# A change to a kernel

A Trainium2 kernel in raw Bass. Each change is traced through the code before it is run; then its result is given, and at the end why.

## The inputs

From the reference program:

~~~python
kernel_name = 'mk_macaron_d1_jaxref_r8_d97eaf'
_drawn_inputs = setup_inputs
def setup_inputs(seed: int=0):
    np.random.seed(seed)
    _w = jnp.asarray
    def _L0_attn_setup():
        import jax, jax.numpy as jnp
        import numpy as np
        HIDDEN = 128
        TILE = 128
        key = jax.random.key(seed)
        ks = jax.random.split(key, 9)
        B, S, D = (2, 512, HIDDEN)
        s = 1.0 / np.sqrt(D)
        return {'batch': jax.random.normal(ks[0], (B, S, D), jnp.float32), 'Wq': jax.random.normal(ks[1], (D, D), jnp.float32) * s, 'bq': jax.random.normal(ks[2], (D,), jnp.float32) * 0.01, 'Wk': jax.random.normal(ks[3], (D, D), jnp.float32) * s, 'bk': jax.random.normal(ks[4], (D,), jnp.float32) * 0.01, 'Wv': jax.random.normal(ks[5], (D, D), jnp.float32) * s, 'bv': jax.random.normal(ks[6], (D,), jnp.float32) * 0.01, 'Wo': jax.random.normal(ks[7], (D, D), jnp.float32) * s, 'bo': jax.random.normal(ks[8], (D,), jnp.float32) * 0.01}
    _L0_attn_in = _L0_attn_setup()
    def _L0_ffn_setup():
        import jax, jax.numpy as jnp
        import numpy as np
        TOP_K = 2
        E = 8
        D = 128
        F = 256
        B, S = (2, 128)
        key = jax.random.key(seed)
        ks = jax.random.split(key, 8)
        sc = 0.02
        return {'x_bsD': jax.random.normal(ks[0], (B, S, D), dtype=jnp.float32), 'router_DE': jax.random.normal(ks[1], (D, E), dtype=jnp.float32) * sc, 'w_in_shared_FD': jax.random.normal(ks[2], (F, D), dtype=jnp.float32) * sc, 'w_out_shared_DF': jax.random.normal(ks[3], (D, F), dtype=jnp.float32) * sc, 'w_swiglu_FD': jax.random.normal(ks[4], (F, D), dtype=jnp.float32) * sc, 'w_in_eDF': jax.random.normal(ks[5], (E, D, F), dtype=jnp.float32) * sc, 'w_swiglu_eDF': jax.random.normal(ks[6], (E, D, F), dtype=jnp.float32) * sc, 'w_out_eFD': jax.random.normal(ks[7], (E, F, D), dtype=jnp.float32) * sc}
    _L0_ffn_in = _L0_ffn_setup()
    _d = {'L0_attn_batch': _L0_attn_in['batch'], 'L0_attn_Wq': _L0_attn_in['Wq'], 'L0_attn_bq': _L0_attn_in['bq'], 'L0_attn_Wk': _L0_attn_in['Wk'], 'L0_attn_bk': _L0_attn_in['bk'], 'L0_attn_Wv': _L0_attn_in['Wv'], 'L0_attn_bv': _L0_attn_in['bv'], 'L0_attn_Wo': _L0_attn_in['Wo'], 'L0_attn_bo': _L0_attn_in['bo'], 'L0_ffn_router_DE': _L0_ffn_in['router_DE'], 'L0_ffn_w_in_shared_FD': _L0_ffn_in['w_in_shared_FD'], 'L0_ffn_w_out_shared_DF': _L0_ffn_in['w_out_shared_DF'], 'L0_ffn_w_swiglu_FD': _L0_ffn_in['w_swiglu_FD'], 'L0_ffn_w_in_eDF': _L0_ffn_in['w_in_eDF'], 'L0_ffn_w_swiglu_eDF': _L0_ffn_in['w_swiglu_eDF'], 'L0_ffn_w_out_eFD': _L0_ffn_in['w_out_eFD']}
    _x0 = _d['L0_attn_batch']
    _d['L0_attn_batch'] = jax.random.normal(jax.random.fold_in(jax.random.key(seed), 1), (16, 512, 128), dtype=_x0.dtype)
    del _x0
    return _d
def setup_inputs(seed=0):
    import zlib
    import numpy as np
    out = dict(_drawn_inputs(seed))
    spreads = {}
    factors = {'L0_attn_bq': 8.0,
     'L0_attn_bk': 8.0,
     'L0_attn_bv': 5.242,
     'L0_attn_bo': 5.433,
     'L0_ffn_router_DE': 8.0,
     'L0_ffn_w_in_shared_FD': 6.836,
     'L0_ffn_w_out_shared_DF': 6.76,
     'L0_ffn_w_swiglu_FD': 6.826,
     'L0_ffn_w_in_eDF': 8.0,
     'L0_ffn_w_swiglu_eDF': 8.0,
     'L0_ffn_w_out_eFD': 8.0}
    for name, (base, spread) in spreads.items():
        noise = np.random.default_rng([zlib.crc32(name.encode()), seed]).standard_normal(out[name].shape)
        drawn = base * np.exp(spread * noise) if base else spread * noise
        out[name] = jnp.asarray(drawn.astype(out[name].dtype))
    for name, factor in factors.items():
        out[name] = (out[name] * factor).astype(out[name].dtype)
    return out
~~~

## The kernel

This version passes the check below. Parts that the changes do not touch are left out, as marked.

~~~python
from contextlib import ExitStack
import concourse.bass as bass
from concourse import mybir
F32 = mybir.dt.float32
F32R = mybir.dt.float32r
BF16 = mybir.dt.bfloat16
I32 = mybir.dt.int32
U32 = mybir.dt.uint32
ACT = mybir.ActivationFunctionType
ALU = mybir.AluOpType
AXX = mybir.AxisListType.X
P = 128
BT = 4
# ... lines 14 to 16 left out
class Steps:
# ... lines 18 to 27 left out
    def mark(self):
        return self.last or (self.sem, self.base + self.n)
    def settle(self):
        self.eng.wait_ge(*self.mark())
    def enter(self, turn, per_turn):
        self.before = self.base + self.n
        self.base, self.n = self.before + turn * per_turn, 0
    def leave(self, turns, per_turn):
        assert self.n == per_turn, f"steps in a turn of the loop: {self.n}, not {per_turn}"
        self.base, self.n = self.before + turns * per_turn, 0
class At:
    def __init__(self, i, buf, uses, total):
        self.i, self.buf, self.uses = i, buf, uses
        self.live = not isinstance(i, int) or 0 <= i < total
def rolled(eng, total, ahead, behind, body, steps=None, per_turn=0, n=2, peel=2):
    first = -(-(behind + peel) // n) * n
    turns = (total - ahead - first) // n
    def peeled(i):
        body(lambda k: At(i + k, (i + k) % n, (i + k) // n, total))
    for i in range(-ahead, first):
        peeled(i)
    with eng.Fori(0, turns) as r:
        if steps:
            steps.enter(r, per_turn)
        for u in range(n):
            body(lambda k: At(first + r * n + (u + k), (first + u + k) % n, r + (first + u + k) // n, total))
        if steps:
            steps.leave(turns, per_turn)
    for i in range(first + turns * n, total + behind):
        peeled(i)
def due(count):
    return not isinstance(count, int) or count > 0
def macaron(nc, batch, wq, bq, wk, bk, wv, bv, wo, bo, router, w_in_sh, w_out_sh, w_sw_sh,
            w_in_e, w_sw_e, w_out_e, out):
    B, S, D = batch.shape
    E, _, F = w_in_e.shape
    N = B * S
    T = N // P
    NB = T // BT
    W = BT * P
    G = S // P
# ... lines 69 to 83 left out
    with ExitStack() as ctx:
# ... lines 85 to 90 left out
        bank = [ctx.enter_context(nc.psum_tensor(f"bank{i}", [P, 512], F32)) for i in range(8)]
# ... lines 92 to 98 left out
        SHH = sb("SHH", [P, 2 * F], F32R)
        SHL = sb("SHL", [P, 2 * F], F32R)
        WOS = sb("WOS", [P, FC, D])
        WT4 = sb("WT4", [P, 4, D])
        RT = sb("RT", [P, E])
        bq_s = sb("bq_s", [P, 1])
        bk_s = sb("bk_s", [P, 1])
        bias_row = sb("bias_row", [1, 2, D])
        one_row = sb("one_row", [1, P])
        ident = sb("ident", [P, P])
        before = sb("before", [P, P], BF16)
# ... lines 110 to 142 left out
        GATE = sb("GATE", [P, 2, BT, TOPK])
# ... lines 144 to 162 left out
        SHH_T = view(FC * W, FC, W)
# ... lines 164 to 166 left out
        KT = view(1536, W)
        PT = view(2048, 2, W)
        OT = view(3072, W)
# ... lines 170 to 173 left out
        H = sb("H", [P, 2, F])
        HT = sb("HT", [P, 2, F])
        Y2 = sb("Y2", [P, 2, TOPK, BT, D])
        big = sb("big", [P, 2, BT, W])
        V = sb("V", [P, 2, G, D])
# ... lines 179 to 181 left out
        R2 = sb("R2", [P, BT, G])
        R3 = sb("R3", [P, BT, 1])
        R4 = sb("R4", [P, BT, 1])
        vec = sem("vector_steps")
        act_s = sem("scalar_steps")
        pool_s = sem("pool_steps")
        k = dict((n, sem(n)) for n in (
            "weights_loaded small_loaded prep_transposed prep_read consts table_done pads_written "
            "stats_done std_done normed xt_turned xt_copied xt_split scored topped tanh_done picked ranked "
            "rank_read gate_done pay0 pay1 placed up0 up1 silu0 silu1 hid0 hid1 down shared_added "
            "xs_turned xs_high xs_low e_up e_silu e_hid e_turned e_copied e_down e_out "
            "a_stats a_std a_normed a_turned a_copied q_made k_made v_made q_ready k_ready v_ready "
            "s_made m_ready probs_ready scaled t_even t_odd c_even c_odd av_made ot_ready proj_made updated "
            "carried_s carried_y kept_split r_stats r_std combined stored_y summed").split())
# ... lines 196 to 208 left out
        def x_block(b):
            return X[:, ds(BT * b.i, BT), :] if not isinstance(b.i, int) else X[:, BT * b.i:BT * b.i + BT, :]
        def cut(buf, at, size):
            return buf[:, at:at + size] if isinstance(at, int) else buf[:, ds(at, size)]
        def cols(buf, b):
            return cut(buf, BT * b.i, BT)
        def tile_of(buf, t):
            return buf[:, t:t + 1, :] if isinstance(t, int) else buf[:, ds(t, 1), :]
        def chunk(ap, j):
            return ap[:, j * P:(j + 1) * P]
# ... lines 219 to 223 left out
        with nc.Block() as block:
# ... lines 225 to 237 left out
            def _(act):
# ... lines 239 to 247 left out
                act.dma_start(bk_s[:, :], bk.rearrange("(d a) -> d a", a=1)).then_inc(small, 16)
                act.dma_start(bias_row[:, 0, :], bv.rearrange("(a d) -> a d", a=1)).then_inc(small, 16)
                act.dma_start(bias_row[:, 1, :], bo.rearrange("(a d) -> a d", a=1)).then_inc(small, 16)
                act.wait_ge(small, 12 * 16)
                act.activation(bq_s[:, :], bq_s[:, :], ACT.Copy, scale=SCALE).then_inc(act_s, 1)
            @block.gpsimd
            def _(pool):
                st = Steps(pool, pool_s)
                for m, v in ((ident, 0.0), (before, 1.0), (ones, 1.0), (one_row, 1.0), (eps_c, EPS), (spare_p, 0.0), (pad_rows, 0.0),
# ... lines 257 to 270 left out
                st.settle()
                st.did(pool.tensor_copy(tile_no[:, :], tile_i[:, :]))
                st.did(pool.tensor_copy(expert_no[:, :], ints[:, E:2 * E]))
                pool.wait_ge(k["consts"], 1)
                st.settle()
                st.did(pool.iota(ints[:, 0:E], pattern=[[CAP, E]], base=0, channel_multiplier=0))
                st.settle()
                st.did(pool.tensor_copy(region[:, :], ints[:, 0:E]))
                st.did(pool.tensor_copy(next_row[:, :], ints[:, 0:E]))
                st.settle()
                st.did(pool.iota(ints[:, 0:1], pattern=[[0, 1]], base=0, channel_multiplier=1))
                st.settle()
                st.did(pool.tensor_copy(part_no[:, :], ints[:, 0:1]))
                st.settle()
                pool.wait_ge(k["pads_written"], 16)
                st.did(pool.iota(ints[:, 0:E], pattern=[[P, E]], base=PADS, channel_multiplier=1))
                st.settle()
                st.did(pool.tensor_copy(pad_rows[:, :, D:D + 1].bitcast(I32), ints[:, 0:E].unsqueeze(2)))
                st.settle()
            @block.tensor
            def _(pe):
                pe.wait_ge(k["small_loaded"], 12 * 16)
                pe.wait_ge(pool_s, 12)
                for c in range(4):
                    pe.transpose(chunk(bank[0], c), wst[:, c, :], ident[:, :])
                for n in range(4):
                    pe.transpose(chunk(bank[1], n), XN[:, 0, n, :], ident[:, :])
                for c in range(FC):
                    mm = pe.transpose(chunk(bank[2], c), wst[:, 4 + c, :], ident[:, :])
                mm.then_inc(k["prep_transposed"], 1)
            @block.vector
            def _(dve):
                st = Steps(dve, vec)
                dve.wait_ge(k["prep_transposed"], 1)
                st.did(dve.tensor_copy(SHT, bank[0][:, :]))
                st.did(dve.tensor_copy(WT4[:, :, :].rearrange("p n d -> p (n d)"), bank[1][:, :]))
                st.did(dve.tensor_copy(WOS[:, :, :].rearrange("p n d -> p (n d)"), bank[2][:, 0:F]))
                st.settle()
                st.did(dve.tensor_copy(SHH[:, :], SHT))
                dve.wait_ge(k["weights_loaded"], 48)
                st.did(dve.tensor_copy(WEH[:, :], stage))
                st.settle()
                st.did(dve.tensor_tensor(SHL[:, :], SHT, SHH[:, :].bitcast(F32), ALU.subtract))
                st.did(dve.tensor_tensor(WEL[:, :], stage, WEH[:, :].bitcast(F32), ALU.subtract))
                st.settle()
                vec_at.append(st.n)
        def xt_bank(done):
            return bank[3 if done else 0]
        def pe_route(pe, b, done):
            n = done + b.i
            pe.wait_ge(k["normed"], n + 1)
# ... lines 322 to 328 stand in the diff
        def pe_score(pe, b, done):
            n = done + b.i
            pe.wait_ge(k["xt_copied"], n + 1)
            if due(n):
                pe.wait_ge(k["rank_read"], n)
            for j in range(BT):
                mm = pe.matmul(bank[1][:, j * E:(j + 1) * E], XT32[:, b.buf, j * P:(j + 1) * P], RT[:, :],
                               start=True, stop=True)
            mm.then_inc(k["scored"], 1)
        def pe_rank(pe, b, done):
            pe.wait_ge(k["picked"], done + b.i + 1)
            rk = bank[1][:, 0:BT * E]
            hot = HOTB[:, :, :].rearrange("p j e -> p (j e)")
            pe.matmul(rk, before[:, :], hot, start=True, stop=False)
            for s in range(1, BT):
                pe.matmul(rk[:, s * E:], ones[:, :], hot[:, 0:(BT - s) * E], start=False, stop=(s == BT - 1))
            tot = bank[1][:, BT * E:(BT + 1) * E]
            for j in range(BT):
                mm = pe.matmul(tot, ones[:, :], hot[:, j * E:(j + 1) * E], start=(j == 0), stop=(j == BT - 1))
            mm.then_inc(k["ranked"], 1)
        def act_copy_xt(act, b, done):
            n = done + b.i
            act.wait_ge(k["xt_turned"], n + 1)
            if due(n - 1):
                act.wait_ge(k["scored"], n - 1)
            if due(n - 1):
                act.wait_ge(k["xt_split"], n - 1)
            act.activation(XT32[:, b.buf, :], xt_bank(done)[:, :], ACT.Copy).then_inc(k["xt_copied"], 1)
        def act_gates(act, b, done):
            n = done + b.i
            act.wait_ge(k["topped"], n + 1)
            if due(n - 1):
                act.wait_ge(k["gate_done"], n - 1)
            act.activation(TNH[:, b.buf, :, :], TOP[:, b.buf, :, 0:TOPK], ACT.Tanh, scale=0.5)\
               .then_inc(k["tanh_done"], 1)
        def act_payload(act, b, done):
            n = done + b.i
            act.wait_ge(k["gate_done"], n + 1)
            if due(BT * TOPK * 16 * (done // 2 + b.uses)):
                act.wait_ge(scattered[b.buf], BT * TOPK * 16 * (done // 2 + b.uses))
            for j in range(BT):
                ins = act.activation(PAY[:, b.buf, 1, j, 0:D], XN[:, b.buf, j, :], ACT.Copy,
                                     scale=GATE[:, b.buf, j, 1:2])
            ins.then_inc(k["pay1"], 1)
        def dve_norm(dve, st, b, done):
            n = done + b.i
            if due(n - 1):
                dve.wait_ge(k["xt_turned"], n - 1)
            if due(n - 1):
                dve.wait_ge(k["pay1"], n - 1)
            for j in range(BT):
                t = BT * b.i + j
                mean = cut(MEAN, t, 1) if done == 0 else MV[:, 1, j, 0:1]
                rstd = cut(RSTD, t, 1) if done == 0 else RST[:, 1, j:j + 1]
                ins = dve.tensor_scalar(XN[:, b.buf, j:j + 1, :], tile_of(X, t), mean, rstd, ALU.subtract, ALU.mult)
            st.signals(ins, k["normed"], n + 1)
        def dve_split(dve, st, b, done):
            dve.wait_ge(k["xt_copied"], done + b.i + 1)
# ... lines 387 to 421 left out
        def dve_payload(dve, st, b, done):
# ... lines 423 to 427 left out
            where = dest[:, :, BT * b.i:BT * b.i + BT] if isinstance(b.i, int) else dest[:, :, ds(BT * b.i, BT)]
# ... lines 429 to 455 left out
        def pe_shared_up(pe, b, done):
# ... lines 457 to 459 left out
            for c in range(FC):
                if due(n):
                    pe.wait_ge(k[f"hid{c}"], n)
                for g in range(2):
# ... lines 464 to 467 left out
                    mm = pe.matmul(ps[:, :], SHH[:, w], hi, start=False, stop=True)
                mm.then_inc(k[f"up{c}"], 1)
# ... lines 470 to 483 left out
        def pe_shared_down(pe, b, done):
# ... lines 485 to 489 left out
            for j in range(BT):
                for c in range(FC):
                    mm = pe.matmul(chunk(bank[6], j), SHH_T[:, c, j * P:(j + 1) * P], WOS[:, c, :],
                                   start=(c == 0), stop=(c == FC - 1))
            mm.then_inc(k["down"], 1)
# ... lines 495 to 499 left out
        with nc.Block() as block:
            @block.sync
            def _(sp):
                def load(at):
# ... lines 504 to 506 left out
                    sp.dma_start(x_block(b), x_t[:, BT * b.i:BT * b.i + BT, :] if isinstance(b.i, int)
                                 else x_t[:, ds(BT * b.i, BT), :]).then_inc(x_loaded[b.buf], 16)
                rolled(sp, NB, 0, 0, load)
            @block.vector
            def _(dve):
# ... lines 512 to 528 left out
                rolled(dve, NB, 0, 0, stats, st, 2 * (BT + 1))
# ... lines 530 to 532 left out
                def body(at):
                    new, b = at(1), at(0)
                    if new.live:
                        dve_norm(dve, st, new, 0)
# ... lines 537 to 546 left out
                rolled(dve, NB, 1, 0, body, st, 2 * (1 + 6 + 1 + 2))
                vec_at[0] = st.base + st.n
            @block.scalar
            def _(act):
                act.wait_ge(k["stats_done"], NB)
                act.activation(STD[:, :], VAR[:, :], ACT.Sqrt, bias=eps_c[:, :]).then_inc(k["std_done"], 1)
                def body(at):
# ... lines 554 to 561 left out
                rolled(act, NB, 1, 0, body)
            @block.tensor
            def _(pe):
                def body(at):
# ... lines 566 to 570 left out
                    if new.live:
                        pe_score(pe, new, 0)
# ... lines 573 to 576 left out
                rolled(pe, NB, 1, 0, body)
            @block.gpsimd
            def _(pool):
                rolled(pool, NB, 0, 0, lambda at: pool_scatter(pool, at(0), 0))
                for s in scattered:
                    pool.wait_ge(s, BT * TOPK * 16 * NB // 2)
        def experts(done):
            first = done == 0
            ffn = 0 if first else 1
            with nc.Block() as block:
                @block.vector
                def _(dve):
# ... lines 589 to 622 left out
                    def body(at):
# ... lines 624 to 642 left out
                    rolled(dve, NT, 2, 2, body, st, 0, n=SLOTS, peel=SLOTS)
                    vec_at[0] = st.base + st.n
                @block.gpsimd
                def _(pool):
# ... lines 647 to 657 left out
                    rolled(pool, NT, 0, 0, send, n=SLOTS)
# ... lines 659 to 676 left out
                def _(act):
                    def body(at):
# ... lines 679 to 685 left out
                        if ld.live:
# ... lines 687 to 689 left out
                            act.activation(HT[:, ld.buf % 2, :], bank[4 + ld.buf % 2][:, 0:F], ACT.Copy)\
                               .then_inc(k["e_copied"], 1)
                        if nx.live:
# ... lines 693 to 695 left out
                            act.activation(XSH[:, nx.buf % 2, :], bank[nx.buf % 2][:, 0:P], ACT.Copy)\
                               .then_inc(k["xs_high"], 1)
                    rolled(act, NT, 2, 1, body, n=SLOTS)
                @block.tensor
                def _(pe):
# ... lines 701 to 704 left out
                    def body(nx, t, ld, od, up_reg, down_reg):
# ... lines 706 to 716 left out
                        if od.live:
# ... lines 718 to 721 left out
                            for c in range(FC):
                                mm = pe.matmul(bank[6 + od.buf % 2][:, 0:D], HT[:, od.buf % 2, c * P:(c + 1) * P],
                                               WOE[:, ds(e * FC * D + c * D, D)], start=(c == 0), stop=(c == FC - 1))
                            mm.then_inc(k["e_down"], 1)
                        if ld.live:
# ... lines 727 to 729 left out
                            for c in range(FC):
                                mm = pe.transpose(chunk(bank[4 + ld.buf % 2], c), H[:, ld.buf % 2, c * P:(c + 1) * P],
                                                  ident[:, :])
                            mm.then_inc(k["e_turned"], 1)
# ... lines 734 to 739 left out
                    def some(lo, hi):
                        of = range(max(lo - 2, 0), min(hi, NT))
                        pe.reg_load(regs[:len(of)], expert_of[0:1, of[0]:of[-1] + 1])
                        for i in range(lo, hi):
                            def at(d):
                                return At(i + d, (i + d) % SLOTS, (i + d) // SLOTS, NT)
                            body(at(2), at(0), at(-1), at(-2), regs[of.index(i)] if i in of else None,
# ... lines 747 to 749 left out
                    with pe.Fori(0, turns) as r:
                        pe.reg_load(regs, expert_of[0:1, ds(r * SLOTS + 2, SLOTS + 2)])
                        for u in range(SLOTS):
                            def at(d):
                                return At(r * SLOTS + (4 + u + d), (4 + u + d) % SLOTS, r + (4 + u + d) // SLOTS, NT)
                            body(at(2), at(0), at(-1), at(-2), regs[u + 2], regs[u])
                    some(4 + turns * SLOTS, NT + 2)
        experts(0)
        def load_y(sp, b, done):
            if due(done + b.i - 1):
                sp.wait_ge(k["combined"], done + b.i - 1)
            src = results_t[:, :, BT * b.i:BT * b.i + BT, :] if isinstance(b.i, int) else results_t[:, :, ds(BT * b.i, BT), :]
            for c in range(TOPK):
                sp.dma_start(Y2[:, b.buf, c, :, :], src[:, c, :, :]).then_inc(y_loaded[b.buf], 8 * 2)
        def up_to(b, more):
            return b.i + more if not isinstance(b.i, int) else min(b.i + more, NB)
        with nc.Block() as block:
            @block.sync
            def _(sp):
                rolled(sp, NB, 0, 0, lambda at: load_y(sp, at(0), 0))
            @block.vector
            def _(dve):
                st = Steps(dve, vec, vec_at[0])
                def maximum(b, a):
                    dve.wait_ge(k["s_made"], BT * b.i + (a + 1))
                    if a == 0 and due(BT * b.i - BT):
                        dve.wait_ge(k["probs_ready"], BT * b.i - BT)
                    st.signals(dve.tensor_reduce(NM[:, b.buf, a, :],
                                                 bank[4 + a % 2][:, :].rearrange("p (g c) -> p g c", c=P),
                                                 AXX, ALU.max, negate=True), k["m_ready"], BT * b.i + (a + 1))
                def normalise(new):
                    if due(new.i):
                        dve.wait_ge(k["a_turned"], new.i)
                    for j in range(BT):
                        ins = dve.tensor_scalar(AN[:, j:j + 1, :], tile_of(X, BT * new.i + j),
                                                MV[:, 0, j, 0:1], RST[:, 0, j:j + 1],
                                                ALU.subtract, ALU.mult)
                    st.signals(ins, k["a_normed"], new.i + 1)
                def add_result(b):
                    dve.wait_ge(k["summed"], b.i + 1)
                    st.signals(dve.tensor_tensor(x_block(b), x_block(b), Y2[:, b.buf, 0, :, :], ALU.add),
                               k["combined"], b.i + 1)
                    return st.mark()
                def moments(b, which, after):
                    dve.wait_ge(*after)
                    carry(dve, 1 + which)
                    for j in range(BT):
                        st.did(dve.bn_stats(ST[:, which, j, :],
                                            tile_of(X, BT * b.i + j).rearrange("p a d -> p (a d)")))
                    return st.mark()
                def mean_var(b, which, after, done_sem):
                    dve.wait_ge(*after)
                    carry(dve, 3 + which)
                    for j in range(BT):
                        ins = dve.bn_aggr(MV[:, which, j, :], ST[:, which, j, :])
                    st.signals(ins, done_sem, b.i + 1)
                def update(c):
                    dve.wait_ge(k["proj_made"], c.i + 1)
                    st.signals(dve.tensor_tensor(x_block(c), bank[3][:, :].rearrange("p (j d) -> p j d", d=D),
                                                 x_block(c), ALU.add), k["updated"], c.i + 1)
                    return st.mark()
                def weight(b, n, after):
                    dve.wait_ge(*after)
                    sm = SUM[:, b.buf, :, :]
                    if n == 0:
                        ins = dve.reciprocal(R1[:, :, :], sm)
                    elif n == 1:
                        ins = dve.tensor_tensor(R2[:, :, :], R1[:, :, :], sm, ALU.mult)
                    elif n == 2:
                        ins = dve.tensor_reduce(R3[:, :, :], R2[:, :, :].unsqueeze(2), AXX, ALU.add)
                    elif n == 3:
                        ins = dve.tensor_scalar(R3[:, :, :], R3[:, :, :], 1e-6, None, ALU.add)
                    elif n == 4:
                        ins = dve.reciprocal(R4[:, :, :], R3[:, :, :])
                    else:
                        ins = dve.tensor_tensor(R2[:, :, :], R1[:, :, :], R4[:, :, :].to_broadcast([P, BT, G]),
                                                ALU.mult)
# ... lines 827 to 891 stand in the diff
                def exps(b, a):
                    act.wait_ge(k["m_ready"], BT * b.i + (a + 1))
                    if a == 0 and due(2 * (b.i - 1)):
                        act.wait_ge(k["t_odd"], 2 * (b.i - 1))
                    for g in range(G):
                        ins = act.activation(big[:, b.buf, a, g * P:(g + 1) * P], chunk(bank[4 + a % 2], g),
                                             ACT.Exp, bias=NM[:, b.buf, a, g:g + 1],
                                             accum_out=SUM[:, b.buf, a, g:g + 1])
                    ins.then_inc(k["probs_ready"], 1)
                def copy_turned(c, g):
                    h = g // 2
                    if g % 2 == 0:
                        act.wait_ge(k["t_even"], 2 * c.i + (h + 1))
                        if due(2 * (2 * c.i + h) - 1):
                            act.wait_ge(k["av_made"], 2 * (2 * c.i + h) - 1)
                        act.activation(PT[:, 0, :], bank[6][:, :], ACT.Copy).then_inc(k["c_even"], 1)
                    else:
                        act.wait_ge(k["t_odd"], 2 * c.i + (h + 1))
                        if due(2 * (2 * c.i + h)):
# ... lines 911 to 917 stand in the diff
                           .then_inc(k["a_std"], 1)
                    if old.live:
                        act.wait_ge(k["r_stats"], old.i + 1)
                        act.activation(SD[:, 1, :], MV[:, 1, :, 1], ACT.Sqrt, bias=eps_c[:, :])\
                           .then_inc(k["r_std"], 1)
                    if out.live:
                        act_gates(act, out, NB)
                    if b.live:
                        exps(b, 0)
                        exps(b, 1)
                    if c.live:
                        copy_turned(c, 0)
                    if b.live:
                        exps(b, 2)
                    if c.live:
                        copy_turned(c, 1)
                    if b.live:
                        exps(b, 3)
                    if c.live:
                        copy_turned(c, 2)
                    if new.live:
                        act.wait_ge(k["a_turned"], new.i + 1)
                        if due(new.i):
                            act.wait_ge(k["v_made"], new.i)
                        act.activation(AXT, bank[0][:, :], ACT.Copy).then_inc(k["a_copied"], 1)
                    if c.live:
                        copy_turned(c, 3)
                    if old.live:
                        act_copy_xt(act, old, NB)
                    if new.live:
                        act.wait_ge(k["q_made"], new.i + 1)
                        if due(BT * new.i):
# ... lines 950 to 965 stand in the diff
                        act.wait_ge(k["v_made"], new.i + 1)
                        if due(4 * (new.i - 1)):
# ... lines 968 to 974 stand in the diff
                    if a == 0:
                        pe.wait_ge(k["q_ready"], b.i + 1)
                        pe.wait_ge(k["k_ready"], b.i + 1)
                    if due(BT * b.i + (a - 1)):
                        pe.wait_ge(k["probs_ready"], BT * b.i + (a - 1))
                    pe.matmul(bank[4 + a % 2][:, :], QT[:, a * P:(a + 1) * P], KT,
                              start=True, stop=True).then_inc(k["s_made"], 1)
                def turn(c, g):
                    name = ("even", "odd")[g % 2]
                    if g == 0:
                        pe.wait_ge(k["scaled"], BT * (c.i + 1))
                    if due(2 * c.i + g // 2):
                        pe.wait_ge(k["c_" + name], 2 * c.i + g // 2)
                    for a in range(BT):
                        mm = pe.transpose(chunk(bank[6 + g % 2], a), big[:, c.buf, a, g * P:(g + 1) * P],
                                          ident[:, :])
                    mm.then_inc(k["t_" + name], 1)
                def times_values(c, g):
                    name = ("even", "odd")[g % 2]
                    if g == 0:
                        pe.wait_ge(k["v_ready"], c.i + 1)
                        if due(c.i):
                            pe.wait_ge(k["ot_ready"], c.i)
                    pe.wait_ge(k["c_" + name], 2 * c.i + (g // 2 + 1))
# ... lines 999 to 1018 stand in the diff
                            pe.wait_ge(k["v_ready"], new.i)
# ... lines 1020 to 1030 stand in the diff
                    if new.live:
                        pe.wait_ge(k["a_copied"], new.i + 1)
                        if due(BT * new.i - 1):
# ... lines 1034 to 1053 stand in the diff
                        for j in range(BT):
                            pe.matmul(chunk(bank[0], j), AXT[:, j * P:(j + 1) * P], WT4[:, 2, :],
# ... lines 1056 to 1066 stand in the diff
                                           Y2[:, ahead.buf, 1, :, :], ALU.add).then_inc(k["summed"], 1)
                    if out.live:
                        pool_scatter(pool, out, NB)
# ... lines 1070 to 1076 stand in the diff
        with nc.Block() as block:
            @block.sync
            def _(sp):
                rolled(sp, NB, 0, 0, lambda at: load_y(sp, at(0), NB))
            @block.tensor
            def _(pe):
                def body(at):
                    new, b = at(1), at(0)
                    if new.live:
                        pe_shared_up(pe, new, NB)
                    if b.live:
                        pe_shared_down(pe, b, NB)
                rolled(pe, NB, 1, 0, body)
            @block.scalar
            def _(act):
                def body(at):
                    new, b = at(1), at(0)
                    if new.live:
                        act_shared(act, new, NB)
                    if b.live:
                        act.wait_ge(k["combined"], NB + b.i + 1)
                        act.dma_start(out_t[:, BT * b.i:BT * b.i + BT, :] if isinstance(b.i, int)
                                      else out_t[:, ds(BT * b.i, BT), :], x_block(b)).then_inc(stored[b.buf], 16)
                        act.wait_ge(stored[b.buf], 16 * (b.uses + 1))
                rolled(act, NB, 1, 0, body)
            @block.vector
            def _(dve):
                st = Steps(dve, vec, vec_at[0])
                def body(at):
                    new, b, nxt = at(1), at(0), at(2)
                    if nxt.live:
                        dve_split_kept(dve, st, nxt)
                    if new.live:
                        dve_shared_mul(dve, st, new, NB)
                    if b.live:
                        dve_shared_add(dve, st, b, NB)
                        dve.wait_ge(y_loaded[b.buf], 32 * (NB // 2 + b.uses + 1))
                        st.settle()
                        st.did(dve.tensor_tensor(x_block(b), x_block(b), Y2[:, b.buf, 0, :, :], ALU.add))
                        st.settle()
                        st.signals(dve.tensor_tensor(x_block(b), x_block(b), Y2[:, b.buf, 1, :, :], ALU.add), k["combined"], NB + b.i + 1)
                rolled(dve, NB, 2, 0, body, st, 2 * 2)
_INS = ["L0_attn_batch", "L0_attn_Wq", "L0_attn_bq", "L0_attn_Wk", "L0_attn_bk", "L0_attn_Wv", "L0_attn_bv",
        "L0_attn_Wo", "L0_attn_bo", "L0_ffn_router_DE", "L0_ffn_w_in_shared_FD", "L0_ffn_w_out_shared_DF",
        "L0_ffn_w_swiglu_FD", "L0_ffn_w_in_eDF", "L0_ffn_w_swiglu_eDF", "L0_ffn_w_out_eFD"]
def kernel(**inputs):
    import numpy as np
    import concourse.bacc as bacc
    from concourse.bass_utils import run_bass_kernel_spmd as run
    nc = bacc.Bacc("TRN2", target_bir_lowering=False, num_devices=1)
    arrays, args = {}, []
# ... lines 1128 to 1136 left out
~~~

## The check

Each version is built for the chip and then run in the instruction-level simulator with its race detector on. The run must end, and the outputs must be finite and agree with the reference within bounds. A version can fail by a data race, a semaphore race, a deadlock, NaN or inf, wrong values, a read of memory that it has not written, or a refusal by the build. The simulator fills memory that was never written with NaN and refuses most reads of bytes that still belong to an earlier tile. The race detector takes semaphore waits and drains, with what follows from them, as order. Queue order serves between TensorE's matmuls and transposes, except in the row-tile case below; on another engine it does not order a compute instruction's write after an earlier compute instruction's read, whatever the distance. It also counts as data races, when nothing orders them, two engines on one PSUM bank and 32-partition quadrant, reads included; two matmuls from different row tiles of one tiling mode into one bank and quadrant; and two Pool instructions in which different Q7 cores both read or both write the same 16 partitions, the cores being counted from each operand's start partition. A wait on an engine's compute instruction covers its earlier compute instructions. Most reads of SBUF or PSUM bytes last written under another tensor's name are refused, padding included.

## Change 1, to the kernel above

~~~diff
--- before.py
+++ after.py
@@ -322,7 +322,7 @@
             if due(n):
                 pe.wait_ge(k["xt_copied"], n)
             if done:
-                pe.wait_ge(k["updated"], b.i + 1)
+                pe.wait_ge(k["updated"], b.i + 2 if not isinstance(b.i, int) else min(b.i + 2, NB))
             for j in range(BT):
                 mm = pe.transpose(chunk(xt_bank(done), j), XN[:, b.buf, j, :], ident[:, :])
             mm.then_inc(k["xt_turned"], 1)
@@ -827,65 +827,64 @@
                     st.did(ins)
                     return st.mark()
                 def scale(b, a):
-                    if a == 0:
-                        st.settle()
                     e3 = big[:, b.buf, a, :].rearrange("p (g c) -> p g c", c=P)
                     st.signals(dve.tensor_tensor(e3, e3, R2[:, a, :].unsqueeze(2).to_broadcast([P, G, P]),
                                                  ALU.mult), k["scaled"], BT * b.i + (a + 1))
                 def body(at):
-                    ahead, new, b, c, old, out = at(2), at(1), at(0), at(-1), at(-2), at(-3)
+                    ahead, new, b, c, upd, old, out = (at(d) for d in range(2, -5, -1))
                     if b.live:
                         maximum(b, 0)
                         maximum(b, 1)
                     if new.live:
                         dve.wait_ge(k["a_std"], new.i + 1)
                         st.did(dve.reciprocal(RST[:, 0, :], SD[:, 0, :]))
+                        rst_new = st.mark()
                     if old.live:
                         dve.wait_ge(k["r_std"], old.i + 1)
                         st.did(dve.reciprocal(RST[:, 1, :], SD[:, 1, :]))
-                    st.settle()
-                    if new.live:
+                        rst_old = st.mark()
+                    if c.live:
+                        for a in range(BT):
+                            scale(c, a)
+                    if b.live:
+                        maximum(b, 2)
+                    if new.live:
+                        dve.wait_ge(*rst_new)
                         normalise(new)
-                    if b.live:
-                        maximum(b, 2)
+                    if upd.live:
+                        updated = update(upd)
+                    if b.live:
+                        maximum(b, 3)
                     if out.live:
                         dve_payload(dve, st, out, NB)
-                    if b.live:
-                        maximum(b, 3)
-                    if out.live:
                         dve_place(dve, st, out, NB)
                     if old.live:
+                        dve.wait_ge(*rst_old)
                         dve_norm(dve, st, old, NB)
                     if ahead.live:
                         added = add_result(ahead)
                     if b.live:
                         r1 = weight(b, 0, (k["probs_ready"], BT * (b.i + 1)))
+                    if upd.live:
+                        seen_u = moments(upd, 1, updated)
+                    if b.live:
+                        r2 = weight(b, 1, r1)
                     if ahead.live:
                         seen = moments(ahead, 0, added)
                     if b.live:
-                        r2 = weight(b, 1, r1)
-                    if c.live:
-                        updated = update(c)
-                    if b.live:
                         r3 = weight(b, 2, r2)
+                    if upd.live:
+                        mean_var(upd, 1, seen_u, k["r_stats"])
+                    if b.live:
+                        r3 = weight(b, 3, r3)
                     if ahead.live:
                         mean_var(ahead, 0, seen, k["a_stats"])
                     if b.live:
-                        r3 = weight(b, 3, r3)
-                    if c.live:
-                        seen = moments(c, 1, updated)
-                    if b.live:
                         r4 = weight(b, 4, r3)
-                    if c.live:
-                        mean_var(c, 1, seen, k["r_stats"])
-                    if b.live:
                         weight(b, 5, r4)
                     if old.live:
                         dve_top(dve, st, old, NB)
-                    if b.live:
-                        for a in range(BT):
-                            scale(b, a)
-                rolled(dve, NB, 2, 3, body, st, 2 * 25)
+                rolled(dve, NB, 2, 4, body, st, 2 * 25)
                 vec_at[0] = st.base + st.n
             @block.scalar
             def _(act):
@@ -911,7 +910,7 @@
                             act.wait_ge(k["av_made"], 2 * (2 * c.i + h))
                         act.activation(PT[:, 1, :], bank[7][:, :], ACT.Copy).then_inc(k["c_odd"], 1)
                 def body(at):
-                    new, b, c, old, out = at(1), at(0), at(-1), at(-2), at(-3)
+                    new, b, c, old, out = at(1), at(0), at(-1), at(-3), at(-4)
                     if new.live:
                         act.wait_ge(k["a_stats"], new.i + 1)
                         act.activation(SD[:, 0, :], MV[:, 0, :, 1], ACT.Sqrt, bias=eps_c[:, :])\
@@ -950,16 +949,15 @@
                             act.wait_ge(k["s_made"], BT * new.i)
                         act.activation(QT, bank[4][:, :], ACT.Identity, bias=bq_s[:, :], scale=SCALE)\
                            .then_inc(k["q_ready"], 1)
+                        act.wait_ge(k["k_made"], new.i + 1)
+                        if due(BT * new.i):
+                            act.wait_ge(k["s_made"], BT * new.i)
+                        act.activation(KT, bank[5][:, :], ACT.Identity, bias=bk_s[:, :]).then_inc(k["k_ready"], 1)
                     if c.live:
                         act.wait_ge(k["av_made"], 4 * (c.i + 1))
                         if due(c.i):
                             act.wait_ge(k["proj_made"], c.i)
                         act.activation(OT, bank[2][:, :], ACT.Copy).then_inc(k["ot_ready"], 1)
-                    if new.live:
-                        act.wait_ge(k["k_made"], new.i + 1)
-                        if due(BT * new.i):
-                            act.wait_ge(k["s_made"], BT * new.i)
-                        act.activation(KT, bank[5][:, :], ACT.Identity, bias=bk_s[:, :]).then_inc(k["k_ready"], 1)
                     if out.live:
                         act_payload(act, out, NB)
                     if new.live:
@@ -968,7 +966,7 @@
                             act.wait_ge(k["av_made"], 4 * (new.i - 1))
                         act.activation(V[:, new.buf, :, :].rearrange("p g d -> p (g d)"), bank[0][:, :], ACT.Copy)\
                            .then_inc(k["v_ready"], 1)
-                rolled(act, NB, 1, 3, body)
+                rolled(act, NB, 1, 4, body)
             @block.tensor
             def _(pe):
                 def score(b, a):
@@ -999,20 +997,23 @@
                     pe.matmul(bank[2][:, :], V[:, c.buf, g, :], PT[:, g % 2, :], start=(g == 0),
                               stop=(g == G - 1)).then_inc(k["av_made"], 1)
                 def body(at):
-                    new, b, c, old, out = at(1), at(0), at(-1), at(-2), at(-3)
+                    new, b, c, old, out = at(1), at(0), at(-1), at(-3), at(-4)
                     if b.live:
                         score(b, 0)
                         score(b, 1)
+                        score(b, 2)
                     if c.live:
                         turn(c, 0)
                         turn(c, 1)
+                    if b.live:
+                        score(b, 3)
                     if out.live:
                         pe_rank(pe, out, NB)
-                    if b.live:
-                        score(b, 2)
                     if c.live:
                         times_values(c, 0)
                         turn(c, 2)
+                        times_values(c, 1)
+                        turn(c, 3)
                     if new.live:
                         pe.wait_ge(k["a_normed"], new.i + 1)
                         if due(new.i):
@@ -1020,11 +1021,7 @@
                         for j in range(BT):
                             mm = pe.transpose(chunk(bank[0], j), AN[:, j, :], ident[:, :])
                         mm.then_inc(k["a_turned"], 1)
-                    if b.live:
-                        score(b, 3)
                     if c.live:
-                        times_values(c, 1)
-                        turn(c, 3)
                         times_values(c, 2)
                     if old.live:
                         pe_route(pe, old, NB)
@@ -1034,20 +1031,12 @@
                             pe.wait_ge(k["probs_ready"], BT * new.i - 1)
                         pe.matmul(bank[4][:, :], WT4[:, 0, :], AXT, start=True, stop=True)\
                           .then_inc(k["q_made"], 1)
-                    if c.live:
-                        times_values(c, 3)
-                    if new.live:
                         if due(BT * new.i):
                             pe.wait_ge(k["probs_ready"], BT * new.i)
                         pe.matmul(bank[5][:, :], WT4[:, 1, :], AXT, start=True, stop=True)\
                           .then_inc(k["k_made"], 1)
                     if c.live:
-                        pe.wait_ge(k["ot_ready"], c.i + 1)
-                        pe.wait_ge(k["xt_copied"], NB + c.i)
-                        for j in range(BT):
-                            pe.matmul(chunk(bank[3], j), OT[:, j * P:(j + 1) * P], WT4[:, 3, :], start=True, stop=False)
-                            mm = pe.matmul(chunk(bank[3], j), one_row[:, :], bias_row[:, 1, :], start=False, stop=True)
-                        mm.then_inc(k["proj_made"], 1)
+                        times_values(c, 3)
                     if old.live:
                         pe_score(pe, old, NB)
                     if new.live:
@@ -1056,11 +1045,18 @@
                                       start=True, stop=False)
                             mm = pe.matmul(chunk(bank[0], j), one_row[:, :], bias_row[:, 0, :], start=False, stop=True)
                         mm.then_inc(k["v_made"], 1)
-                rolled(pe, NB, 1, 3, body)
+                    if c.live:
+                        pe.wait_ge(k["ot_ready"], c.i + 1)
+                        pe.wait_ge(k["xt_copied"], NB + c.i - 1 if not isinstance(c.i, int) else NB + max(c.i - 1, 0))
+                        for j in range(BT):
+                            pe.matmul(chunk(bank[3], j), OT[:, j * P:(j + 1) * P], WT4[:, 3, :], start=True, stop=False)
+                            mm = pe.matmul(chunk(bank[3], j), one_row[:, :], bias_row[:, 1, :], start=False, stop=True)
+                        mm.then_inc(k["proj_made"], 1)
+                rolled(pe, NB, 1, 4, body)
             @block.gpsimd
             def _(pool):
                 def body(at):
-                    ahead, old, out = at(2), at(-2), at(-3)
+                    ahead, old, out = at(2), at(-3), at(-4)
                     if ahead.live:
                         pool.wait_ge(y_loaded[ahead.buf], 32 * (ahead.uses + 1))
                         pool.tensor_tensor(Y2[:, ahead.buf, 0, :, :], Y2[:, ahead.buf, 0, :, :],
@@ -1070,7 +1066,7 @@
                     if old.live:
                         pool.wait_ge(k["xt_copied"], NB + old.i + 1)
                         pool.tensor_copy(cut(XTR, W * old.i, W), XT32[:, old.buf, :]).then_inc(k["xt_split"], 1)
-                rolled(pool, NB, 2, 3, body)
+                rolled(pool, NB, 2, 4, body)
                 for s in scattered:
                     pool.wait_ge(s, BT * TOPK * 16 * NB)
         experts(NT)
~~~

### Trace

1. Hunks in order.
 - `pe_route`: the `updated` target becomes `b.i + 2`, capped at NB; it guards bank 3.
 - DVE: `scale` loses its `st.settle()` and now runs for `c`, one trip after `weight`. `update` and moments 1 move to `upd` = at(-2), `old` to at(-3), `out` to at(-4). The settle after the reciprocals becomes marks `rst_new` and `rst_old`.
 - ACT: old/out shift by one, and `k_ready` (KT, bank 5) goes ahead of `ot_ready`.
 - PE: the order of scores, turns, values and k is changed. The projection (bank 3) goes last and waits `xt_copied` at NB + c.i - 1.
 - Pool: old/out shift. All four `rolled` calls get behind = 4.

2. Sizes: N = 8192, T = 64, NB = 16, G = 4, W = 512. DVE has `rolled(dve, NB, 2, 4, ...)`: first = 6, turns = (16-2-6)//2 = 4, so trips -2 to 5 are peeled, 6 to 13 are in the loop, and 14 to 19 are peeled. Trip 19 has out = 15, the last block. PE and ACT (ahead 1): turns = (16-1-6)//2 = 4, tail 14 to 19. Does `2 * 25` still match? The printed `did` calls per trip remain 2 reciprocals, 8 `bn_stats` and 6 weights. The hidden calls are kept and a settle adds no step, so the constant stands.

3. Bank 3: is a projection read before it is overwritten? In trip i, proj(c = i-1) writes it, and update(upd = i-1) reads it in trip i+1. In trip i+1, route(old = i-2) waits `updated` >= i, which is exactly update(i-1). At the end, route(15) in trip 18 waits min(17, 16) = 16, met in trip 17. After route in trip i, `act_copy_xt(old = i-3)` raises `xt_copied` to NB + i - 2, and proj waits NB + (i-1) - 1, the same number.

4. Trip 2 has no route (old = -1), so what keeps proj(1) from overwriting bank 3 before update(0) has read it? Its `xt_copied` target is only NB. `k_made` for new = 3 comes before proj on PE and waits `probs_ready` >= 12, which is exps(2,3), which waits `m_ready` of maximum(2,3). DVE issues that maximum after `update(upd)`, so the wait covers it. From trip 3 on, route's wait does the job, trips 15 and 16 included, where new is dead. Bank 3 is ordered.

5. Is there a cycle in trip i? PE score(b,2) needs exps(b,0), which needs maximum(b,0) and `t_odd` 2(i-1), finished by turn(i-2,3) in the previous trip. The turns need `scaled` 4i, issued by DVE after maximum(b,1). ACT's exps(b,2) needs maximum(b,2), after the scales. `times_values(c,1)` needs copy_turned(c,1), which follows exps(b,2), and score(b,2) is issued earlier still. q needs `a_copied`; k needs exps(b,3), whose score PE issues before it. ACT's `k_ready` before `ot_ready` waits for `k_made` and `s_made` 4·new, both of which PE issues ahead of times_values(c,3). Update(upd) needs the previous trip's proj. No cycle is seen in the printed lines.

6. Buffers. `big` has two slots; exps(b) waits until block b-2 has been fully turned. V[new.buf] was last read for block new-2 = c, and `v_ready` waits `av_made` 4(new-1), which covers all of c. KT is rewritten after `s_made` 4·new. MV[:, 1] and SD[:, 1]: DVE waits `r_std` for old before dve_norm, and mean_var(upd) comes later behind `seen_u`. RST[:, 0] is rewritten after `a_std`, which follows mean_var of the previous trip, itself after the previous normalise. RST[:, 1] likewise follows `r_std`. These close.

7. R2 as a write after reads: weight(b,1) rewrites R2 while scale(c,·) has read it earlier in the same trip. `weight(b, 1, r1)` waits for weight(b,0), issued after all four scales, and a wait on that instruction covers them. Closed.

8. R2 as a read after a write: who orders weight(b,5) before scale? Weight 5 does `dve.tensor_tensor(R2[:, :, :], R1..., R4...)` with `st.did(ins)`, and its mark is discarded. Before the change the next reader was scale(b,0) behind `st.settle()`. Now the reader is scale(c,0) in the next trip, with no settle. The Trainium skill's Vector engine page says the per-op DRAIN does not make a same-engine read-after-write safe, so queue order does not close this.

9. Take the first occurrence. DVE trip 0: b = 0, old = -3 and out = -4 are dead. Its last instruction is weight(0,5), after mean_var(ahead = 2) and weight(0,4); `dve_top` is skipped. DVE trip 1 then runs:
 - maximum(1,0): waits `s_made` 5; a == 0 with BT·1 - BT = 0 gives no `probs_ready` wait.
 - maximum(1,1): waits `s_made` 6.
 - `a_std` >= 3 for new = 2, then the reciprocal; `rst_new` is taken but not yet waited for.
 - old = -2 is dead.
 - scale(0,0): reads R2.

10. Can one of those waits imply weight(0,5)? Score(1,0) waits `q_ready` 2, `k_ready` 2 and `probs_ready` 3; score(1,1) waits `probs_ready` 4. These lead to exps of block 0 and to trip 0 normalise(1), all issued before weight(0,0) or needing nothing after it. `a_std` 3 is ACT's first instruction of trip 1 and waits `a_stats` 3, from mean_var(2), issued before weight(0,4). ACT's and PE's trip 0 queues wait on `m_ready` and `a_normed`, again earlier DVE work. The first wait that would cover weight 5 is `s_made` for score(1,2), through exps(1,0) and maximum(1,0), but maximum(b,2) is issued after the scales. Nothing orders weight(0,5)'s write with scale(0,0)'s read.

11. Trips 2 and 3 have the same gap, since old was dead in trips 1 and 2. From trip 4 on, `dve_top` lies between; its body is left out and may hold a settle, but that does not help trip 1. The intervening maxima and reciprocal give distance, which is not a wait. The bodies of `did` and `signals` are also left out, but the explicit `wait_ge` between dependent weights shows that ordering is written by hand.

12. The banks, the two-slot buffers and the waits for a deadlock close. The R2 read in trip 1 has no ordering on any schedule. The arithmetic may even come out right, since several DVE instructions lie between, but the race detector accepts only waits and drains. The forecast is a data race on R2 between weight(0,5) and scale(0,·).

Verdict before the run: it fails with a data race (chance of passing: 13 in 100).

### Result

The version failed with a data race.

~~~text
RaceCondition: Single-core race (core 0)
READ(R2) without proper synchronization with prior op WRITE(R2) which is DVE instruction #1189, but this READ is only synchronized with DVE instructions through #1188.
Prior Instruction I-3230 : DVE TensorTensor wait:S[vector_steps]>=282 out=[dt.float32@R2_set:[[16, 128], [1, 16]]] in=[dt.float32@R1_set:[[16, 128], [1, 16]], dt.float32@R4_set:[[4, 128], [1, 4], [0, 4]]] op=AluOpType.mult  update:S[vector_steps]++1
Current Instruction I-3237 : DVE TensorTensor out=[dt.float32@big_set:[[4096, 128], [1, 512]]] in=[dt.float32@big_set:[[4096, 128], [1, 512]], dt.float32@R2_set:[[16, 128], [1, 4], [0, 128]]] op=AluOpType.mult  update:S[scaled]++1
~~~

## Trying a fix

Steps 8 to 10 found this fault. Prior I-3230, DVE instruction #1189, is `weight(b, 5, r4)`, waiting `vector_steps` 282; current I-3237 is a `scale(c, a)` read of R2, ordered only through #1188. Restoring the removed `st.settle()` before the first scale supplies the missing wait.

~~~diff
--- before.py
+++ after.py
@@ -828,4 +828,6 @@
                     return st.mark()
                 def scale(b, a):
+                    if a == 0:
+                        st.settle()
                     e3 = big[:, b.buf, a, :].rearrange("p (g c) -> p g c", c=P)
                     st.signals(dve.tensor_tensor(e3, e3, R2[:, a, :].unsqueeze(2).to_broadcast([P, G, P]),
~~~

Before each block's first scale, the settle waits for the latest DVE instruction, in trip 1 the reciprocal, which covers the previous trip's weight 5. It adds no step, so `2 * 25` stands, and waits only for work already issued, so it adds no cycle. The later scales follow the same wait. The deferred scaling and new order remain. The bank 3 handover and left-out bodies, such as `carry`, could still hide a second race. Chance of passing: 85 in 100.

The patched version passed the check.

The run confirms that the restored settle orders weight 5 ahead of the scales in the simulator; the patched version was not run on a chip. The patch removes the reported race with a real wait. It also makes the scales wait for the reciprocals, which they do not read; the one-trip delay of the scales stays. The printed lines show no second place that needs the same mend.

## Why change 1 failed

The rule that decides the case is the check's: on the DVE a read after a write needs a wait or a drain that covers the write. Before the change, the settle inside `scale` at `a == 0` protected these lines. The Trainium skill's VectorE page agrees that the per-op DRAIN does not suffice, but one intervening DVE op removed the stale read measured on trn2. Three lie between in trip 1, so likely only the checker objects, and the wait that the patch adds likely changes no value on a chip.

The trace in hindsight. Step 8 found the unordered pair, and steps 9 and 10 decided it by checking the waits of trip 1. Recounted, `turns` = 4, `s_made` 5 and 6, `probs_ready` 3 and 4, `a_std` 3 and route's `updated` target hold. Step 8 cited the DRAIN warning without the page's remark about one intervening op; step 12 allowed that the values may come out right. The step count of `2 * 25` and the effect of `dve_top` rested on left-out lines. The patched version keeps the rest of the change and passes, which supports steps 2 to 7 for the simulator. The trace named no second fault, and none showed.

To carry over. When a software-pipelining change moves a consumer into the next trip and drops its settle, look for a wait or drain before the first consumer that covers the producer, directly or through other engines, above all in early trips where intermediate stages are dead.
